# A change to a kernel

A Trainium2 kernel in raw Bass. Each change is traced through the code before it is run; then its result is given, and at the end why.

## The inputs

The reference program's inputs, by name, type and shape:

~~~text
L0_attn_hidden_states: float32 [16, 256, 128]
L0_attn_Wq: float32 [128, 128]
L0_attn_Wk: float32 [128, 128]
L0_attn_Wv: float32 [128, 128]
L0_attn_conv_q: float32 [128, 4]
L0_attn_conv_k: float32 [128, 4]
L0_attn_conv_v: float32 [128, 4]
L0_attn_Wb: float32 [4, 128]
L0_attn_Wmix: float32 [4, 128]
L0_attn_norm_w: float32 [32]
L0_attn_Wo: float32 [128, 128]
L0_ffn_Wq: float32 [128, 128]
L0_ffn_bq: float32 [128]
L0_ffn_Wk: float32 [128, 128]
L0_ffn_bk: float32 [128]
L0_ffn_Wv: float32 [128, 128]
L0_ffn_bv: float32 [128]
L0_ffn_Wo: float32 [128, 128]
L0_ffn_bo: float32 [128]
L0_ffn_gW: float32 [128, 8]
L0_ffn_gb: float32 [8]
L0_ffn_W1: float32 [8, 128, 256]
L0_ffn_b1: float32 [8, 256]
L0_ffn_W2: float32 [8, 256, 128]
L0_ffn_b2: float32 [8, 128]
L0_ffn_ln1_g: float32 [128]
L0_ffn_ln1_b: float32 [128]
L0_ffn_ln2_g: float32 [128]
L0_ffn_ln2_b: float32 [128]
L1_attn_w_in: float32 [128, 512]
L1_attn_conv_w: float32 [256, 1, 4]
L1_attn_conv_b: float32 [256]
L1_attn_w_B: float32 [256, 16]
L1_attn_w_C: float32 [16, 256]
L1_attn_w_out: float32 [256, 128]
L1_ffn_Wg: float32 [8, 128]
L1_ffn_W1: float32 [8, 256, 128]
L1_ffn_W2: float32 [8, 128, 256]
L1_ffn_W3: float32 [8, 256, 128]
L2_attn_w1: float32 [128, 128]
L2_attn_w2: float32 [128, 128]
L2_attn_v: float32 [128, 1]
L2_ffn_centroids: float32 [8, 128]
L2_ffn_ln_g: float32 [128]
L2_ffn_ln_b: float32 [128]
L2_ffn_w1: float32 [8, 128, 512]
L2_ffn_b1: float32 [8, 512]
L2_ffn_w2: float32 [8, 512, 128]
L2_ffn_b2: float32 [8, 128]
L3_attn_pos_embed: float32 [4, 256, 128]
L3_attn_W_Q: float32 [16, 128, 64]
L3_attn_b_Q: float32 [16, 64]
L3_attn_W_K: float32 [16, 128, 64]
L3_attn_b_K: float32 [16, 64]
L3_attn_W_V: float32 [16, 128, 64]
L3_attn_b_V: float32 [16, 64]
L3_attn_W_O: float32 [16, 64, 128]
L3_attn_b_O: float32 [128]
L3_ffn_gate_w: float32 [6, 128]
L3_ffn_gate_b: float32 [6]
L3_ffn_ew1: float32 [6, 128, 128]
L3_ffn_ew2: float32 [6, 128, 128]
L3_ffn_ew3: float32 [6, 128, 128]
L3_ffn_fc1: float32 [128, 128]
L3_ffn_fc2: float32 [128, 128]
L3_ffn_fc3: float32 [128, 128]
~~~

## The kernel

This version passes the check below. Parts that the changes do not touch are left out, as marked.

~~~python
from contextlib import ExitStack, contextmanager
import math
import concourse.bass as bass
import numpy as np
from concourse import mybir
F32 = mybir.dt.float32
BF16 = mybir.dt.bfloat16
I32 = mybir.dt.int32
ALU = mybir.AluOpType
ACT = mybir.ActivationFunctionType
AX = mybir.AxisListType
P = 128
# ... lines 13 to 17 left out
GB = 4
GT = GB * P
GRP = TOK // GT
LN_EPS = 1e-5
@contextmanager
def phase(nc, names, steps=1, spent=()):
    with ExitStack() as ctx:
        sems = [ctx.enter_context(nc.semaphore(n)) for n in names]
        step = ctx.enter_context(nc.Fori(0, steps)) if steps > 1 else 0
        with nc.Block() as block:
            yield block, step, sems
        numbers = sorted(s.num for s in sems + list(spent))
# ... lines 30 to 33 left out
            nc.sync.sem_clear(range(numbers[0], numbers[0] + run))
            numbers = numbers[run:]
        nc.all_engine_barrier()
class Chain:
    def __init__(self, engine, sem):
        self.engine, self.sem, self.count = engine, sem, 0
    def __call__(self, instruction):
        self.count += 1
        instruction.then_inc(self.sem, 1)
        self.engine.wait_ge(self.sem, self.count)
class Memory:
    def __init__(self, nc, ctx):
        self.nc, self.ctx = nc, ctx
    def sb(self, name, shape, dt=F32):
# ... lines 48 to 115 stand in the diff
class Constants:
    def __init__(self, mem):
        self.ident = mem.sb("ident", [P, P])
        self.ones = mem.sb("ones", [P, P])
        self.warm = mem.sb("warm", [P, 1])
        self.triu = mem.sb("triu", [P, P])
        self.minus_half = mem.sb("minus_half", [P, GB])
        self.future = mem.sb("future", [P, P], BF16)
        self.zero = mem.sb("zero", [P, 2, PITCH])
EARLY_ROWS = 4
ROW = D + 16
class State:
    def __init__(self, mem):
        self.x = mem.sb("x_tok", [P, BLK, D])
        self.xn = mem.sb("xn_tok", [P, BLK, D])
        self.xnt = mem.sb("xn_ch", [P, TOK])
# ... lines 132 to 139 left out
def load_table(act, c, func):
    act.activation(c.warm[:, :], c.ones[:, 0:1], func)
def keep_busy(pe, c, bank, count):
    for _ in range(count):
        pe.matmul(bank[:, :], c.ident[:, :], c.ident[:, :], start=True, stop=True)
class Norm:
    def __init__(self, nc, ctx, c, name, src, dst, dst_ch=None, gain=None, shift=None, combined=None, router=None, ready=(), banks=2,
# ... lines 147 to 149 left out
        self.c, self.src, self.dst, self.dst_ch, self.gain, self.shift = c, src, dst, dst_ch, gain, shift
# ... lines 151 to 154 left out
        self.rstd = mem.sb(name + "_rstd", [P, GRP, GB])
        self.bias = mem.sb(name + "_bias", [P, GRP, GB])
        self.norm = mem.sb(name + "_norm", [P, 3, GB, D]) if dst is None else None
# ... lines 158 to 161 left out
        (self.gate_ready, self.stats_ready, self.rstd_ready, self.bias_ready, self.norm_ready, self.gained, self.turned, self.ch_saved,
         self.routed) = self.sems = [ctx.enter_context(nc.semaphore(f"{name}_{n}")) for n in
                                     ("gate_ready", "stats_ready", "rstd_ready", "bias_ready", "norm_ready", "gained", "turned",
                                      "ch_saved", "routed")]
        self.done = self.norm_ready if gain is None else self.gained
    def rows(self, g):
        return slice(g * GB, (g + 1) * GB)
    def out(self, g):
        return self.norm[:, g % 3, :, :] if self.dst is None else self.dst[:, self.rows(g), :]
# ... lines 171 to 174 left out
    def statistics(self, dve, link, g):
# ... lines 176 to 184 left out
    def root(self, pool, link, g):
        pool.wait_ge(self.stats_ready, g + 1)
        r = self.rstd[:, g, :]
        link(pool.tensor_scalar(r, self.mv[:, g, :, 1], LN_EPS, None, ALU.add))
        pool.tensor_tensor(r, r, self.c.minus_half[:, :], ALU.pow).then_inc(self.rstd_ready, 1)
    def centre(self, dve, g):
        dve.wait_ge(self.rstd_ready, g + 1)
        dve.scalar_tensor_tensor(self.bias[:, g, :], self.mv[:, g, :, 0], -1.0, self.rstd[:, g, :], ALU.mult, ALU.mult)\
           .then_inc(self.bias_ready, 1)
    def normalize(self, act, g):
        act.wait_ge(self.bias_ready, g + 1)
        if self.dst is None and g >= 3:
            act.wait_ge(self.turned, g - 2)
        for j in range(GB):
            ins = act.activation(self.out(g)[:, j, :], self.src[:, g * GB + j, :], ACT.Identity, bias=self.bias[:, g, j:j + 1],
                                 scale=self.rstd[:, g, j:j + 1])
        ins.then_inc(self.norm_ready, 1)
    def scale(self, dve, link, g):
        dve.wait_ge(self.norm_ready, g + 1)
# ... lines 204 to 206 left out
    def turn(self, pe, g):
        pe.wait_ge(self.done, g + 1)
        if g >= self.banks:
            pe.wait_ge(self.ch_saved, g - self.banks + 1)
        for j in range(GB):
            ins = pe.transpose(self.pt[g % self.banks][:, j, :], self.out(g)[:, j, :], self.c.ident[:, :])
        ins.then_inc(self.turned, 1)
    def save_ch(self, act, g):
        act.wait_ge(self.turned, g + 1)
        act.activation(self.dst_ch[:, g * GT:(g + 1) * GT], self.pt[g % self.banks][:, :, :].rearrange("p a b -> p (a b)"), ACT.Copy)\
           .then_inc(self.ch_saved, 1)
# ... lines 218 to 234 left out
def layer_norm(nc, c, name, src, dst, dst_ch=None, gain=None, shift=None, combined=None, fetch=(), fetched=None, router=None,
               ready=(), spent=(), landed=None, blank=(), columns=None):
    AHEAD = 2
    with ExitStack() as ctx:
        n = Norm(nc, ctx, c, name, src, dst, dst_ch, gain, shift, combined, router, ready, columns=columns)
        spare = Memory(nc, ctx).psum(name + "_spare", [P, P]) if router is not None else None
        with phase(nc, [name + "_dve_step", name + "_pool_step"], spent=n.sems + list(spent)) as (block, _, (dve_step, pool_step)):
            if fetch:
                @block.sync
                def _(sp):
                    for to, what in fetch:
                        sp.dma_start(to, what).then_inc(fetched, 16)
# ... lines 247 to 264 left out
            def _(pool):
                link = Chain(pool, pool_step)
                for tile in blank:
                    link(pool.memset(tile, 0.0))
                for g in range(GRP):
                    n.root(pool, link, g)
            if dst_ch is not None:
                @block.tensor
                def _(pe):
                    if router is not None:
# ... lines 275 to 277 left out
                        pe.wait_ge(n.rstd_ready, 1)
# ... lines 279 to 287 left out
            def _(act):
                late = AHEAD if gain is not None else 1
                if combined:
                    load_table(act, c, ACT.Silu)
                    for g in range(3):
                        if landed:
                            act.wait_ge(landed[g], 16)
                        n.open_gate(act, g)
                for g in range(GRP + AHEAD):
                    if g < GRP:
                        n.normalize(act, g)
                    if combined and g + 3 < GRP:
                        if landed:
                            act.wait_ge(landed[g + 3], 16)
# ... lines 302 to 304 left out
def norm_and_norm(nc, c, st, second, columns, cent, score, fetch, fetched, ready, ffn, ffn_fetched, landed):
    E = cent.shape[1]
    with ExitStack() as ctx:
# ... lines 308 to 311 left out
        first = mem.sb("n2_first", [P, GRP, GB])
        bias = mem.sb("n2_bias", [P, GRP, GB])
        scaled = mem.sb("n2_scaled", [P, E])
# ... lines 315 to 322 left out
        with phase(nc, names, spent=landed) as (block, _, sems):
            (gate_ready, stats_ready, first_ready, second_ready, bias_ready, norm_ready, turned, ch_saved, cent_ready, offset_ready,
             routed, dve_step, pool_step) = sems
            def rows(g):
                return slice(g * GB, (g + 1) * GB)
            @block.sync
            def _(sp):
                for to, what in fetch:
                    sp.dma_start(to, what).then_inc(fetched, 16)
                for to, what in ffn:
                    sp.dma_start(to, what).then_inc(ffn_fetched, 16)
            @block.vector
            def _(dve):
                link = Chain(dve, dve_step)
                def statistics(g):
# ... lines 338 to 345 left out
                def centre(g):
                    dve.wait_ge(first_ready, g + 1)
                    dve.scalar_tensor_tensor(bias[:, g, :], mv[:, g, :, 0], -1.0, first[:, g, :], ALU.mult, ALU.mult).then_inc(bias_ready, 1)
                for m in range(GRP + 1):
# ... lines 350 to 353 left out
                    if m == 1:
                        dve.wait_ge(*ready)
                        dve.tensor_scalar(scaled[:, :], cent[:, :], columns[:, 0:1], None, ALU.mult).then_inc(cent_ready, 1)
                        dve.tensor_scalar(shifts[:, :], c.ones[:, :], columns[:, 1:2], None, ALU.mult).then_inc(cent_ready, 1)
# ... lines 358 to 366 left out
            def _(pool):
                link = Chain(pool, pool_step)
                def first_root(g):
# ... lines 370 to 372 left out
                    pool.tensor_tensor(r, r, c.minus_half[:, :], ALU.pow).then_inc(first_ready, 1)
                def second_root(g):
# ... lines 375 to 379 left out
                    pool.tensor_tensor(t, t, c.minus_half[:, :], ALU.pow).then_inc(second_ready, 1)
# ... lines 381 to 386 left out
            def _(pe):
                def turn(g):
                    pe.wait_ge(norm_ready, g + 1)
                    if g >= 2:
                        pe.wait_ge(ch_saved, g - 1)
                    for j in range(GB):
                        ins = pe.transpose(pt[g % 2][:, j, :], st.xn[:, g * GB + j, :], c.ident[:, :])
                    ins.then_inc(turned, 1)
# ... lines 395 to 416 left out
            def _(act):
                def open_gate(g):
                    act.wait_ge(landed[g], 16)
# ... lines 420 to 422 left out
                def normalize(g):
                    act.wait_ge(bias_ready, g + 1)
                    for j in range(GB):
                        ins = act.activation(st.xn[:, g * GB + j, :], st.x[:, g * GB + j, :], ACT.Identity, bias=bias[:, g, j:j + 1],
                                             scale=first[:, g, j:j + 1])
                    ins.then_inc(norm_ready, 1)
                def save_ch(g):
                    act.wait_ge(turned, g + 1)
                    act.activation(st.xnt[:, g * GT:(g + 1) * GT], pt[g % 2][:, :, :].rearrange("p a b -> p (a b)"), ACT.Copy)\
                       .then_inc(ch_saved, 1)
# ... lines 433 to 444 left out
def experts(nc, c, st, name, src_ch, w_tok, n_exp, chunks, func, w1, w2, b1=None, w3=None, b2=None, residual=None, ready=(), spent=(),
# ... lines 446 to 451 left out
    with ExitStack() as ctx:
# ... lines 453 to 459 left out
        py = [mem.psum(f"{name}_py{k}", [P, GB, D]) for k in range(2)]
# ... lines 461 to 478 left out
        with phase(nc, [name + "_" + n for n in names], GRP // G, spent=list(spent) + (first.sems + second.sems if closing else [])) as (block, i, sems):
            (h1_ready, h3_ready, act_ready, hidden_ready, y_ready, added, w_ready, wt_ready, wt_saved, bias_ready,
             bias_added, dve_step, pool_step, gate_ready, combined, stored, shifted, prob_ready) = sems
# ... lines 482 to 486 left out
                def _(sp):
                    for to, what in fetch:
                        sp.dma_start(to, what).then_inc(fetched, 16)
            @block.tensor
            def _(pe):
                for sem, count in ready:
                    pe.wait_ge(sem, count)
                def up(u):
# ... lines 495 to 499 left out
                    if gated:
                        pe.matmul(ph3[u % 2][:, :], w3[:, unit, :], x, start=True, stop=True).then_inc(h3_ready, 1)
# ... lines 502 to 517 left out
                def bias(g):
# ... lines 519 to 523 left out
                    ins.then_inc(bias_ready, 1)
# ... lines 525 to 682 left out
                def _(pool):
                    link = Chain(pool, pool_step)
                    for g in range(G):
                        first.root(pool, link, g)
                        second.root(pool, link, g)
            if out is not None:
                @block.sync
                def _(sp):
                    for g in range(G):
                        sp.wait_ge(combined, g + 1)
                        sp.dma_start(out[:, g * GB:(g + 1) * GB, :], st.x[:, g * GB:(g + 1) * GB, :]).then_inc(stored, 16)
                    sp.wait_ge(stored, 16 * G)
CHUNK = 32
HEADS = 4
HD = 32
CPB = P // CHUNK
# ... lines 699 to 702 left out
        self.same = mem.sb("gd_m_same", [P, P])
        self.causal = mem.sb("gd_m_causal", [P, P])
        self.strict = mem.sb("gd_m_strict", [P, CHUNK, CHUNK])
        self.heads = mem.sb("gd_m_heads", [P, HEADS])
# ... lines 707 to 867 left out
            def _(pool):
                pool.memset(eps[:, :], 1e-6).then_inc(set_, 1)
                for t in range(CH):
                    if t >= 2:
                        pool.wait_ge(gates_made, t - 1)
                    pool.tensor_copy(xs[:, t % 2, :].rearrange("p (s i) -> p s i", s=BATCH), x[:, :, t, :]).then_inc(x_ready, 1)
# ... lines 874 to 920 left out
        E, wide, S = self.E, BLK * self.E, len(self.size)
# ... lines 922 to 933 left out
        self.lane, self.first, self.fresh, self.place = (take(wide) for _ in range(4))
        self.seen = early
        self.small = take(BLK)
        by_expert = [take(S * E) for _ in range(4)]
        self.filled, _, self.until, self.base = (t.rearrange("p (s e) -> p s e", e=E) for t in by_expert)
# ... lines 939 to 963 left out
def recur(nc, c, st, m, w_o, norm_w, inv, eps, fetch, fetched, r, gate_b, sent_sems):
    with ExitStack() as ctx:
# ... lines 966 to 979 left out
        py = mem.psum("gr_py", [P, SG, P])
# ... lines 981 to 989 left out
        with nc.allow_non_contiguous_dma(reason="biases beside an expert's weights"), phase(nc, names) as (block, _, sems):
# ... lines 991 to 997 left out
            def rows(n):
                return slice(n * CHUNK, (n + 1) * CHUNK)
# ... lines 1000 to 1011 left out
            def _(pe):
# ... lines 1013 to 1024 left out
                def values(t):
                    pe.wait_ge(in_ready, 3 * t + 2)
                    pe.wait_ge(inv_loaded[t % 2], 16 * CPB * (t // 2 + 1))
# ... lines 1028 to 1041 left out
                def from_state(t):
                    pe.wait_ge(state_saved, CPB * t)
# ... lines 1044 to 1123 left out
            def _(act):
# ... lines 1125 to 1133 left out
                def squares(t):
                    act.wait_ge(mixed, t + 1)
                    act.activation(square[:, :, :], o[:, t % 2, :, :], ACT.Square, scale=HD ** -0.5).then_inc(squared, 1)
                def root(t):
                    act.wait_ge(power_sum, t + 1)
                    act.activation(power[:, t % 2, :], power[:, t % 2, :], ACT.Sqrt, bias=eps[:, 0:1]).then_inc(root_ready, 1)
                def save_back(t):
                    act.wait_ge(back_ready, t + 1)
                    act.activation(by_seq[:, :, t, :], py[:, :, :].rearrange("p g (j i) -> p (g j) i", i=CHUNK), ACT.Copy,
                                   scale=norm_w[:, 0:1]).then_inc(back_saved, 1)
# ... lines 1144 to 1164 left out
            def _(dve):
# ... lines 1166 to 1191 left out
                def scale(t):
                    dve.wait_ge(root_ready, t + 1)
                    link(dve.reciprocal(power[:, t % 2, :], power[:, t % 2, :]))
                    heads = o[:, t % 2, :, :].rearrange("p g (h x) -> p (g h) x", x=HD)
# ... lines 1196 to 1202 left out
                def clear():
# ... lines 1204 to 1208 left out
                def compare():
# ... lines 1210 to 1214 left out
                    for e in range(E):
                        mine = r.prob[:, :, e:e + 1]
# ... lines 1217 to 1342 left out
            def _(pe):
                for n in range(8):
                    for i in range(4):
                        b = 4 * n + i
                        ins = pe.matmul(banks[n][:, i, :], m.q_ch[:, b * P:(b + 1) * P], w_o[:, :], start=True, stop=True)
                    ins.then_inc(out_ready, 1)
            @block.scalar
            def _(act):
                for n in range(0, 8, 2):
                    act.wait_ge(out_ready, n + 1)
                    act.activation(st.s[:, 4 * n:4 * n + 4, :], banks[n][:, :, :], ACT.Copy).then_inc(out_saved_act, 1)
            @block.vector
            def _(dve):
                for n in range(1, 8, 2):
                    dve.wait_ge(out_ready, n + 1)
                    dve.tensor_copy(st.s[:, 4 * n:4 * n + 4, :], banks[n][:, :, :]).then_inc(out_saved_dve, 1)
class HeadState:
    def __init__(self, mem):
        heads, hd, row = 16, 8, 32
# ... lines 1362 to 1369 left out
        self.eighth = mem.sb("l0a_eighth", [P, 4, 4])
        self.first = mem.sb("l0a_first", [P, 4, 4])
        self.own = mem.sb("l0a_own", [P, 4])
        self.v = mem.sb("l0a_v", [P, 2, 2, heads, row])
        self.peak = mem.sb("l0a_peak", [P, 4, 2, 4, row])
    def pairs(self, a):
# ... lines 1376 to 1378 left out
        for s in range(4):
            mine = slice(row * s, row * s + row)
            found += [(self.wo[mine, :], a["L0_ffn_Wo"].rearrange("g d s c -> s (g d) c")[s])]
            for to, name in ((self.bq, "bq"), (self.bk, "bk"), (self.bv, "bv")):
                found.append((to[mine, 0:1], a["L0_ffn_" + name].rearrange("g d s -> (g d) s")[:, s:s + 1]))
        return found
def layers01(nc, c, st, a, landed, band, gathered, scattered, sent_sems, returned):
    E, F = 8, 256
    U = E * F // P
    with ExitStack() as ctx:
        mem = Memory(nc, ctx)
        r = TopTwo(mem, *(nc.dram_tensor("l0x_" + n, (TopTwo.ROWS, D), F32, kind="Internal").ap() for n in ("sent", "made")))
        gw = mem.sb("l0f_gw", [P, E])
        gb = mem.sb("l0f_gb", [P, E])
        columns = mem.sb("l0f_columns", [P, 2])
        heads_fetched, ffn_fetched, x_fetched, gates_fetched = (
            ctx.enter_context(nc.semaphore("l0_" + n)) for n in ("heads_fetched", "ffn_fetched", "x_fetched", "gates_fetched"))
        with ExitStack() as inner:
            mem = Memory(nc, inner)
            w3 = mem.sb("l0_w_qkv", [P, 3, P])
            taps = mem.sb("l0_taps", [P, 3, 4])
            w_gates = mem.sb("l0_w_gates", [P, 2 * HEADS])
            w_o = mem.sb("l0_w_o", [P, D])
            norm_w = mem.sb("l0_norm_w", [P, 1])
# ... lines 1403 to 1417 stand in the diff
                         (columns[:, 0:1], a["L0_ffn_ln1_g"][0:1, :].rearrange("o d -> d o")),
                         (columns[:, 1:2], a["L0_ffn_ln1_b"][0:1, :].rearrange("o d -> d o"))]
                attention16(nc, c, st, m, h, inv, eps, r.flat()[:, 0:CPB * CHUNK * CHUNK].rearrange("p (n b i) -> p n b i", n=CPB, i=CHUNK), heads_fetched,
                            16 * len(fetch), gates, gates_fetched)
            r.scratch(st.g[:, :, :].rearrange("p b d -> p (b d)"))
            layer_norm(nc, c, "l0n1", st.g, st.xn, st.xnt, router=(gw, r.logits, "p b e -> p b e"),
                       ready=((gates_fetched, 16 * len(gates)),), columns=columns)
            ffn = [(r.all[:, :, n * F:(n + 1) * F], a["L0_ffn_" + w].rearrange("p (e f) x -> p e (f x)", f=F // P)) for n, w in enumerate(("W1", "W2"))]
            ffn += [(r.all[:, :, 2 * F + f], a["L0_ffn_b1"].rearrange("p (e f) -> p f e", f=F // P)[:, f, :]) for f in range(F // P)]
            ffn.append((r.all[:, :, 2 * F + F // P:], a["L0_ffn_b2"].unsqueeze(0).to_broadcast([P, E, D])))
            recur(nc, c, st, m, w_o, norm_w, inv, eps, ffn, ffn_fetched, r, gb, sent_sems)
        INNER, STATES, TAPS = 256, 16, 4
        PARTS = INNER // P
# ... lines 1431 to 1434 left out
        next_fetched, next_ffn_fetched = (ctx.enter_context(nc.semaphore("l1_" + n)) for n in ("fetched", "ffn_fetched"))
# ... lines 1436 to 1448 left out
        with ExitStack() as inner:
            mem = Memory(nc, inner)
            norm1 = Norm(nc, inner, c, "norm1", st.x, st.xn, st.xnt, combined=st, router=(next_gw, score, "p b e -> p e b"),
                         ready=(next_ready,), banks=1, borrowed=True)
            sent_experts(nc, c, st, mem, r, columns, (a["L0_ffn_ln2_g"], a["L0_ffn_ln2_b"]), (ffn_fetched, 16 * len(ffn)), sent_sems,
                         a["x"], x_fetched, next_fetch,
                         next_fetched, (w_b[:, :, :], w_c[:, :, :, :]), norm1, returned, spent=[ffn_fetched, x_fetched, gates_fetched])
        mem = Memory(nc, ctx)
        w1, w3 = (r.flat()[:, n * U * P:(n + 1) * U * P].rearrange("p (u x) -> p u x", x=P) for n in range(2))
        w2 = mem.sb("l1f_w2", [P, E1 * H1 // P, D])
        ffn = [(w1[:, :, :], a["L1_ffn_W1"]), (w3[:, :, :], a["L1_ffn_W3"]), (w2[:, :, :], a["L1_ffn_W2"])]
        sent = nc.dram_tensor("l1x_sent", (TOK, D), F32, kind="Internal").ap()
        made = nc.dram_tensor("l1x_made", (TOK, D), F32, kind="Internal").ap()
        layer1(nc, c, st, (w_in, taps, conv_b, w_b, w_c, w_out), next_ready, (w1, w3, w2), ffn, next_ffn_fetched, score, sent, made, band,
               gathered, scattered, landed, [next_fetched, next_ffn_fetched])
def sent_experts(nc, c, st, mem, r, columns, closing, ready, sent_sems, x_in, x_fetched, fetch, fetched, blank, norm1, returned, spent):
    PAIRS = r.tiles // 2
    RING = 4
    F = 2
# ... lines 1468 to 1472 left out
    rows = mem.sb("l0x_rows", [P, RING, 2, D])
    xt = mem.sb("l0x_xt", [P, 3, 2 * P])
    w = mem.sb("l0x_w", [P, RING, 2, r.SIZE])
    bias = w[:, :, :, 2 * F * P:]
# ... lines 1477 to 1481 left out
    rstd = mem.sb("l0x_rstd", [P, GRP + 2, 2, GB])
    centre = mem.sb("l0x_centre", [P, GRP + 2, 2, GB])
    ph, py, pt = banks("ph", 4), banks("py", 2), banks("pt", 2)
# ... lines 1485 to 1487 left out
    with ExitStack() as ctx:
        loaded = [ctx.enter_context(nc.semaphore(f"l0x_loaded{n}")) for n in range(RING)]
        stored = [ctx.enter_context(nc.semaphore(f"l0x_stored{n}")) for n in range(RING)]
        with phase(nc, ["l0x_" + n for n in names], spent=spent + loaded + stored + norm1.sems) as (block, _, sems):
            (turned, xt_saved, w_copied, up_ready, relu_act, relu_dve, y_ready, y_saved, blanked, summed, acc_ready, stats_ready,
             rstd_ready, centre_ready, normed, n_turned, gate_made, gate_taken, dve_step, pool_step) = sems
# ... lines 1494 to 1535 left out
            def _(pe):
                def turn(i):
                    pe.wait_ge(loaded[i % RING], 16 * (i // RING + 1))
                    if i >= 2:
                        pe.wait_ge(xt_saved, i - 1)
                    for j in range(2):
                        ins = pe.transpose(pt[i % 2][:, j, :], rows[:, i % RING, j, :], c.ident[:, :])
                    ins.then_inc(turned, 1)
# ... lines 1544 to 1608 left out
            def _(act):
                def save_xt(i):
                    act.wait_ge(turned, i + 1)
                    act.activation(xt[:, i % 3, :].rearrange("p (j x) -> p j x", j=2), pt[i % 2][:, 0:2, :], ACT.Identity,
                                   bias=columns[:, 1:2], scale=columns[:, 0:1]).then_inc(xt_saved, 1)
                def relu(i):
                    if i >= 2:
                        act.wait_ge(y_ready, i - 1)
                    for j in range(2):
                        if by_act(i, j):
                            act.wait_ge(up_ready, 2 * i + j + 1)
                            for f in range(F):
                                act.activation(hidden[:, i % 2, j, f, :], ph[2 * (i % 2) + j][:, f, :], ACT.Relu,
                                               bias=bias[:, i % RING, j, f:f + 1]).then_inc(relu_act, 1)
                def normalize(g):
                    act.wait_ge(centre_ready, g + 1)
                    for j in range(GB):
                        ins = act.activation(st.g[:, g * GB + j, :], st.g[:, g * GB + j, :], ACT.Identity, bias=centre[:, g, 0, j:j + 1],
                                             scale=rstd[:, g, 0, j:j + 1])
                    ins.then_inc(normed, 1)
                def normalize_next(g):
                    act.wait_ge(centre_ready, g + 3)
                    for j in range(GB):
                        ins = act.activation(st.xn[:, g * GB + j, :], st.x[:, g * GB + j, :], ACT.Identity, bias=centre[:, g + 2, 1, j:j + 1],
                                             scale=rstd[:, g + 2, 1, j:j + 1])
                    ins.then_inc(norm1.norm_ready, 1)
# ... lines 1635 to 1642 left out
                def make_gate(g):
# ... lines 1644 to 1646 left out
                    act.activation(gate_ch[:, g % 2, :], py[1][:, :, :].rearrange("p j x -> p (j x)"), ACT.Silu, bias=norms[:, 1:2],
                                   scale=norms[:, 0:1]).then_inc(gate_made, 1)
# ... lines 1649 to 1658 left out
            def _(dve):
# ... lines 1660 to 1664 left out
                mine = {}
# ... lines 1666 to 1686 left out
                def save_y(i):
# ... lines 1688 to 1690 left out
                    dve.tensor_tensor(y[:, i % RING, :, :], py[i % 2][:, 0:2, :], bias[:, i % RING, :, F:], ALU.add).then_inc(y_saved, 1)
# ... lines 1692 to 1705 left out
                def statistics(g):
# ... lines 1707 to 1716 left out
                def centring(x):
                    dve.wait_ge(rstd_ready, x + 3)
# ... lines 1719 to 1755 left out
            def _(pool):
# ... lines 1757 to 1767 left out
                def all_stored(pairs):
                    for n in range(RING):
                        pool.wait_ge(stored[n], 16 * len(range(n, pairs, RING)))
                def root(x):
                    pool.wait_ge(stats_ready, x + 3)
                    part = sides(x)
                    v = rstd[:, x + 2, part, :]
                    link(pool.tensor_scalar(v, moments[:, x + 2, part, :, 1], LN_EPS, None, ALU.add))
                    half = c.minus_half[:, :].unsqueeze(1).to_broadcast([P, part.stop - part.start, GB])
                    pool.tensor_tensor(v, v, half, ALU.pow).then_inc(rstd_ready, 1)
# ... lines 1778 to 1797 left out
def attention16(nc, c, st, m, h, inv, eps, at, fetched, count, gates, gates_fetched):
    HEADS, HD, ROW = 16, 8, 32
    QUADS = HEADS // 4
# ... lines 1801 to 1803 left out
    LAG = 5
# ... lines 1805 to 1831 left out
    with ExitStack() as ctx:
        mem = Memory(nc, ctx)
        wq, wk, wv, wo, bq, bk, bv, bo, own, v, peak = h.wq, h.wk, h.wv, h.wo, h.bq, h.bk, h.bv, h.bo, h.own, h.v, h.peak
# ... lines 1835 to 1852 left out
        with phase(nc, names, spent=[fetched]) as (block, _, sems):
# ... lines 1854 to 1861 left out
            def _(sp):
                for t in range(CH):
                    sp.dma_start(mine(t), lanes(t)).then_inc(tri_loaded, 16)
                for to, what in gates:
                    sp.dma_start(to, what).then_inc(gates_fetched, 16)
                sp.wait_ge(inverted, 1)
                for t in range(CH):
                    sp.dma_start(lanes(t), mine(t)).then_inc(tri_stored, 16)
                sp.wait_ge(tri_stored, 16 * CH)
# ... lines 1871 to 2042 left out
                def normalize(n):
                    b, s = n // QUADS, n % QUADS
                    got = px[:, 1, :].rearrange("p (t g c) -> p t g c", t=2, g=4)
                    link(dve.reciprocal(recip[:, n % 2, :, :], got[:, :, :, HD]))
                    to = zn[:, b % 2, :, :].rearrange("p t (g x) -> p t g x", g=4)[:, :, :, HD * s:HD * s + HD]
                    return dve.tensor_tensor(to, got[:, :, :, 0:HD], recip[:, n % 2, :, :].unsqueeze(3).to_broadcast([P, 2, 4, HD]), ALU.mult)
# ... lines 2049 to 2087 left out
def layer1(nc, c, st, w, ready, w_ffn, fetch, fetched, score, sent, made, band, gathered, scattered, landed, spent):
# ... lines 2089 to 2092 left out
    E, T, ROUNDS, V = 8, 3, 12, 5
# ... lines 2094 to 2102 left out
        w1, w3, w2 = w_ffn
# ... lines 2104 to 2112 left out
        own = mem.sb("l1c_own", [P, E + 1])
# ... lines 2114 to 2124 left out
        base = mem.sb("l1c_base", [P, E, T + 1])
# ... lines 2126 to 2128 left out
        part = mem.sb("l1c_part", [P, E])
# ... lines 2130 to 2132 left out
        seen = mem.sb("l1c_seen", [P, E, BLK])
# ... lines 2134 to 2142 left out
        rows = mem.sb("l1x_rows", [P, 2, GB, D])
# ... lines 2144 to 2155 left out
        py = mem.psum("l1x_py", [P, GB, D])
# ... lines 2157 to 2163 left out
        with phase(nc, names, spent=spent) as (block, _, sems):
# ... lines 2165 to 2311 left out
                def turn(e):
                    pe.wait_ge(gathered[e], 16 * GB)
                    if e >= 1:
                        pe.wait_ge(xt_saved, e)
                    for j in range(GB):
                        ins = pe.transpose(pt[:, j, :], rows[:, e % 2, j, :], c.ident[:, :])
                    ins.then_inc(turned, 1)
# ... lines 2319 to 2626 left out
def layer2_mix_and_choose(nc, c, st, band, w1, w2, v, ready, scores, chosen, slot, second, src_tok, sent, made, n_exp, count, spent, early):
# ... lines 2628 to 2633 left out
    LAG = 8
# ... lines 2635 to 2641 left out
    T = WAYS - 1
# ... lines 2643 to 2664 left out
        own = mem.sb("l2c_own", [P, 1])
# ... lines 2666 to 2671 left out
        base = mem.sb("l2c_base", [P, T + 1])
# ... lines 2673 to 2677 left out
        part = mem.sb("l2c_part", [P, 1])
# ... lines 2679 to 2681 left out
        before = mem.sb("l2c_before", [P, BLK + 1])
        one = mem.sb("l2c_one", [P, n_exp * BLK])
        need = mem.sb("l2c_need", [P, 1])
        seen = mem.sb("l2s_seen", [P, n_exp, BLK])
        lane = mem.sb("l2s_lane", [P, n_exp])
        first = mem.sb("l2s_first", [P, n_exp])
# ... lines 2688 to 2713 left out
        with phase(nc, names, spent=spent) as (block, _, sems):
# ... lines 2715 to 3051 left out
def layers23(nc, c, st, a, out, landed, band, returned, last_sent, last_brought):
    E, F = 8, 512
    U = E * F // P
    sent = nc.dram_tensor("l2x_sent", (TOK, ROW), F32, kind="Internal").ap()
    made = nc.dram_tensor("l2x_made", (TOK, D), F32, kind="Internal").ap()
    with ExitStack() as ctx:
# ... lines 3058 to 3065 left out
        fetched, ffn_fetched = (ctx.enter_context(nc.semaphore("l2_" + n)) for n in ("fetched", "ffn_fetched"))
# ... lines 3067 to 3086 left out
        NEXT, HEADS, HD = 6, 16, 64
# ... lines 3088 to 3122 left out
def layer3_attention(nc, c, st, w, ready, fetch, fetched, spent, logits, gate_b, r, sent_sems):
    HEADS, HD = 16, 64
# ... lines 3125 to 3131 left out
        for what, n, at in PLAN:
# ... lines 3133 to 3177 left out
            def _(sp):
                for to, what in fetch:
                    sp.dma_start(to, what).then_inc(fetched, 16)
                empty = r.sent.rearrange("(p r) d -> p (r d)", p=P)
                for n in starts:
                    size = min(4 * D, long - n)
                    sp.dma_start(empty[:, n:n + size], nothing[:, 0:size]).then_inc(cleared, 16)
# ... lines 3185 to 3264 left out
                def turn(m):
                    pe.wait_ge(prob_ready, 2 * m + 2)
                    if m >= 1:
                        pe.wait_ge(turned_saved, m)
                    for h in range(2):
                        for j in range(3):
                            ins = pe.transpose(pt[:, h, j * P:(j + 1) * P], prob[:, m % 4, h, j * P:(j + 1) * P], c.ident[:, :])
                    ins.then_inc(turn_ready, 1)
# ... lines 3273 to 3507 left out
        py = [inner.enter_context(nc.psum_tensor(f"l2x_py{n}", [P, GB, D], F32)) for n in range(2)]
        loads = [f"l2x_loaded{e}" for e in range(EARLY_ROWS, E)]
        def rows(e):
            return st.early_rows(e) if e < EARLY_ROWS else later[:, (e - EARLY_ROWS) * GB:(e - EARLY_ROWS + 1) * GB, :]
# ... lines 3512 to 3515 left out
            def _(sp):
                for e in range(EARLY_ROWS, E):
                    part = sent[e * GT:(e + 1) * GT, :].rearrange("(b p) d -> p b d", p=P)
                    sp.dma_start(rows(e), part).then_inc(loaded[e], 16)
                for there in returned:
                    sp.wait_ge(there, 16 * BLK // 2)
                for g in range(GRP):
                    part = made[g * GT:(g + 1) * GT, :].rearrange("(b p) d -> p b d", p=P)
                    sp.dma_start(st.g[:, g * GB:(g + 1) * GB, :], part).then_inc(arrived[g], 16)
            @block.gpsimd
            def _(pool):
                for e in range(E):
                    pool.wait_ge(y_saved, e + 1)
                    for j in range(GB):
                        token = rows(e)[:, j, D:D + 1].bitcast(I32)
                        pool.indirect_dma_start(made[:, :], bass.IndirectOffsetOnAxis(token, 0), y[:, e % 2, j, :], None, compute_op=ALU.add)\
                            .then_inc(returned[e % 2], 16)
# ... lines 3533 to 3535 left out
                def turn(e):
                    pe.wait_ge(loaded[e], 16)
                    if e >= 2:
                        pe.wait_ge(xt_saved, e - 1)
                    for j in range(GB):
                        ins = pe.transpose(pt[e % 2][:, j, :], rows(e)[:, j, 0:D], c.ident[:, :])
                    ins.then_inc(turned, 1)
# ... lines 3543 to 3598 left out
def last_experts(nc, c, st, r, units, ready, spent, sent_sems, returned, out):
    PAIRS = r.tiles // 2
    RING = 4
# ... lines 3602 to 3607 left out
        rows = mem.sb("l3x_rows", [P, RING, 2, D])
# ... lines 3609 to 3617 left out
        pt, p1, p3, py = banks("pt"), banks("p1"), banks("p3"), banks("py")
# ... lines 3619 to 3654 left out
                def turn(i):
                    pe.wait_ge(loaded[i % RING], 16 * (i // RING + 1))
                    if i >= 2:
                        pe.wait_ge(xt_saved, i - 1)
                    for j in range(2):
                        ins = pe.transpose(pt[i % 2][:, j * P:(j + 1) * P], rows[:, i % RING, j, :], c.ident[:, :])
                    ins.then_inc(turned, 1)
# ... lines 3662 to 3827 left out
        c, st = Constants(mem), State(mem)
        landed = [ctx.enter_context(nc.semaphore(f"l1_landed{g}")) for g in range(GRP)]
# ... lines 3830 to 3842 left out
def rows(b, n=128):
    return np.broadcast_to(b, (n,) + b.shape)
# ... lines 3845 to 3922 left out
~~~

## The check

Each version is built for the chip and then run in the instruction-level simulator with its race detector on. The run must end, and the outputs must be finite and agree with the reference within bounds. A version can fail by a data race, a semaphore race, a deadlock, NaN or inf, wrong values, a read of memory that it has not written, or a refusal by the build. The simulator fills memory that was never written with NaN and refuses most reads of bytes that still belong to an earlier tile.

## Change 1, to the kernel above

~~~diff
--- before.py
+++ after.py
@@ -48,68 +48,125 @@
         return self.ctx.enter_context(self.nc.sbuf_tensor(name, shape, dt))
     def psum(self, name, shape, dt=F32):
         return self.ctx.enter_context(self.nc.psum_tensor(name, shape, dt))
-def opening(nc, c, m, h, pairs):
-    with phase(nc, ["filled", "cut", "zero", "same", "clear", "loaded_sp", "loaded_act"]) as (block, _, sems):
-        filled, cut, zero, same, clear, loaded_sp, loaded_act = sems
-        @block.sync
-        def _(sp):
-            mine = pairs[0::2]
-            for dst, src in mine:
-                sp.dma_start(dst, src).then_inc(loaded_sp, 16)
-            sp.wait_ge(loaded_sp, 16 * len(mine))
-        @block.scalar
-        def _(act):
-            mine = pairs[1::2]
-            for dst, src in mine:
-                act.dma_start(dst, src).then_inc(loaded_act, 16)
-            act.wait_ge(loaded_act, 16 * len(mine))
-        @block.gpsimd
-        def _(pool):
-            pool.memset(c.ident[:, :], 0.0).then_inc(filled, 1)
-            pool.memset(c.ones[:, :], 1.0).then_inc(filled, 1)
-            pool.memset(c.minus_half[:, :], -0.5).then_inc(filled, 1)
-            pool.memset(c.triu[:, :], 1.0).then_inc(filled, 1)
-            pool.memset(c.future[:, :], 0.0).then_inc(filled, 1)
-            pool.memset(c.zero[:, :, :], 0.0).then_inc(filled, 1)
-            pool.wait_ge(filled, 6)
-            pool.affine_select(out=c.ident[:, :], in_=c.ident[:, :], compare_op=ALU.not_equal, fill=1.0,
-                               base=0, pattern=[[-1, P]], channel_multiplier=1).then_inc(cut, 1)
-            pool.affine_select(out=c.triu[:, :], in_=c.triu[:, :], compare_op=ALU.is_gt, fill=0.0,
-                               base=0, pattern=[[1, P]], channel_multiplier=-1).then_inc(cut, 1)
-            pool.affine_select(out=c.future[:, :], in_=c.future[:, :], compare_op=ALU.is_ge, fill=-1e5,
-                               base=0, pattern=[[-1, P]], channel_multiplier=1).then_inc(cut, 1)
-            pool.memset(m.same[:, :], 0.0).then_inc(zero, 1)
-            pool.memset(m.causal[:, :], 0.0).then_inc(zero, 1)
-            pool.memset(m.heads[:, :], 0.0).then_inc(zero, 1)
-            pool.memset(m.strict[:, :, :], 1.0).then_inc(zero, 1)
-            pool.wait_ge(zero, 4)
-            for n in range(CPB):
-                part = slice(n * CHUNK, (n + 1) * CHUNK)
-                pool.memset(m.same[part, part], 1.0).then_inc(same, 1)
-                pool.memset(m.causal[part, part], 1.0).then_inc(same, 1)
-                pool.memset(m.heads[part, n:n + 1], 1.0).then_inc(same, 1)
-            pool.wait_ge(same, 3 * CPB)
-            pool.affine_select(out=m.causal[:, :], in_=m.causal[:, :], compare_op=ALU.is_ge, fill=0.0,
-                               base=0, pattern=[[1, P]], channel_multiplier=-1).then_inc(cut, 1)
-            pool.affine_select(out=m.strict[:, :, :], in_=m.strict[:, :, :], compare_op=ALU.is_gt, fill=0.0,
-                               base=0, pattern=[[-1, CHUNK], [1, CHUNK]], channel_multiplier=0).then_inc(cut, 1)
-            pool.memset(h.v[:, :, :, :, :], 1.0).then_inc(clear, 1)
-            pool.memset(h.peak[:, :, :, :, :], 0.0).then_inc(clear, 1)
-            pool.memset(h.eighth[:, :, :], 1.0).then_inc(clear, 1)
-            pool.wait_ge(clear, 3)
-            pool.affine_select(out=h.eighth[:, :, :], in_=h.eighth[:, :, :], compare_op=ALU.is_ge, fill=0.0,
-                               base=0, pattern=[[-32, 4], [-8, 4]], channel_multiplier=1).then_inc(cut, 1)
-            pool.wait_ge(cut, 6)
-            pool.affine_select(out=h.eighth[:, :, :], in_=h.eighth[:, :, :], compare_op=ALU.is_ge, fill=0.0,
-                               base=7, pattern=[[32, 4], [8, 4]], channel_multiplier=-1).then_inc(cut, 1)
-            pool.wait_ge(cut, 7)
-            pool.tensor_tensor(h.own[:, :], h.eighth[:, 0, :], h.eighth[:, 1, :], ALU.add).then_inc(cut, 1)
-            for n in range(2, 4):
-                pool.wait_ge(cut, 6 + n)
-                pool.tensor_tensor(h.own[:, :], h.own[:, :], h.eighth[:, n, :], ALU.add).then_inc(cut, 1)
-            pool.affine_select(out=h.first[:, :, :], in_=h.eighth[:, :, :], compare_op=ALU.is_ge, fill=0.0,
-                               base=0, pattern=[[32, 4], [8, 4]], channel_multiplier=-1).then_inc(cut, 1)
-            pool.wait_ge(cut, 11)
+def opening(nc, c, m, h, st, x, pairs):
+    LAG = 2
+    BY_ACT = 3
+    with ExitStack() as ctx:
+        n = Norm(nc, ctx, c, "norm0", st.x, st.xn, st.xnt)
+        landed = [ctx.enter_context(nc.semaphore(f"x_landed{g}")) for g in range(GRP)]
+        names = ["filled", "cut", "zero", "same", "clear", "loaded_sp", "loaded_act", "scaled", "norm0_dve_step", "norm0_pool_step"]
+        with phase(nc, names, spent=n.sems + landed) as (block, _, sems):
+            filled, cut, zero, same, clear, loaded_sp, loaded_act, scaled, dve_step, pool_step = sems
+            @block.sync
+            def _(sp):
+                for g in range(0, GRP, 2):
+                    sp.dma_start(st.x[:, n.rows(g), :], x[:, n.rows(g), :]).then_inc(landed[g], 16)
+                mine = pairs[0::2]
+                for dst, src in mine:
+                    sp.dma_start(dst, src).then_inc(loaded_sp, 16)
+                sp.wait_ge(loaded_sp, 16 * len(mine))
+            @block.scalar
+            def _(act):
+                def normalize(g):
+                    act.wait_ge(n.bias_ready, g + 1)
+                    for j in range(BY_ACT):
+                        ins = act.activation(n.out(g)[:, j, :], st.x[:, g * GB + j, :], ACT.Identity, bias=n.bias[:, g, j:j + 1],
+                                             scale=n.rstd[:, g, j:j + 1])
+                    ins.then_inc(n.norm_ready, 1)
+                for g in range(1, GRP, 2):
+                    act.dma_start(st.x[:, n.rows(g), :], x[:, n.rows(g), :]).then_inc(landed[g], 16)
+                mine = pairs[1::2]
+                for dst, src in mine:
+                    act.dma_start(dst, src).then_inc(loaded_act, 16)
+                act.wait_ge(filled, 3)
+                load_table(act, c, ACT.Identity)
+                for g in range(GRP + 1):
+                    if g < GRP:
+                        normalize(g)
+                    if g >= 1:
+                        n.save_ch(act, g - 1)
+                act.wait_ge(loaded_act, 16 * len(mine))
+            @block.vector
+            def _(dve):
+                link = Chain(dve, dve_step)
+                def normalize(g):
+                    dve.wait_ge(n.bias_ready, g + 1)
+                    for j in range(BY_ACT, GB):
+                        ins = dve.tensor_scalar(n.out(g)[:, j, :], st.x[:, g * GB + j, :], n.rstd[:, g, j:j + 1], n.bias[:, g, j:j + 1],
+                                                ALU.mult, ALU.add)
+                    ins.then_inc(scaled, 1)
+                for g in range(GRP + LAG):
+                    if g < GRP:
+                        dve.wait_ge(landed[g], 16)
+                        n.statistics(dve, link, g)
+                    if 0 <= g - 1 < GRP:
+                        n.centre(dve, g - 1)
+                    if g >= LAG:
+                        normalize(g - LAG)
+            @block.tensor
+            def _(pe):
+                pe.wait_ge(cut, 1)
+                for g in range(GRP):
+                    pe.wait_ge(scaled, g + 1)
+                    n.turn(pe, g)
+            @block.gpsimd
+            def _(pool):
+                link = Chain(pool, pool_step)
+                pool.memset(c.ident[:, :], 0.0).then_inc(filled, 1)
+                pool.memset(c.minus_half[:, :], -0.5).then_inc(filled, 1)
+                pool.memset(c.ones[:, :], 1.0).then_inc(filled, 1)
+                pool.wait_ge(filled, 3)
+                pool.affine_select(out=c.ident[:, :], in_=c.ident[:, :], compare_op=ALU.not_equal, fill=1.0,
+                                   base=0, pattern=[[-1, P]], channel_multiplier=1).then_inc(cut, 1)
+                n.root(pool, link, 0)
+                pool.memset(c.triu[:, :], 1.0).then_inc(filled, 1)
+                pool.memset(c.future[:, :], 0.0).then_inc(filled, 1)
+                n.root(pool, link, 1)
+                pool.memset(c.zero[:, :, :], 0.0).then_inc(filled, 1)
+                pool.wait_ge(filled, 6)
+                pool.affine_select(out=c.triu[:, :], in_=c.triu[:, :], compare_op=ALU.is_gt, fill=0.0,
+                                   base=0, pattern=[[1, P]], channel_multiplier=-1).then_inc(cut, 1)
+                n.root(pool, link, 2)
+                pool.affine_select(out=c.future[:, :], in_=c.future[:, :], compare_op=ALU.is_ge, fill=-1e5,
+                                   base=0, pattern=[[-1, P]], channel_multiplier=1).then_inc(cut, 1)
+                pool.memset(m.same[:, :], 0.0).then_inc(zero, 1)
+                pool.memset(m.causal[:, :], 0.0).then_inc(zero, 1)
+                pool.memset(m.heads[:, :], 0.0).then_inc(zero, 1)
+                n.root(pool, link, 3)
+                pool.memset(m.strict[:, :, :], 1.0).then_inc(zero, 1)
+                pool.wait_ge(zero, 4)
+                n.root(pool, link, 4)
+                pool.wait_ge(n.rstd_ready, 5)
+                for k in range(CPB):
+                    part = slice(k * CHUNK, (k + 1) * CHUNK)
+                    pool.memset(m.same[part, part], 1.0).then_inc(same, 1)
+                    pool.memset(m.causal[part, part], 1.0).then_inc(same, 1)
+                    pool.memset(m.heads[part, k:k + 1], 1.0).then_inc(same, 1)
+                pool.wait_ge(same, 3 * CPB)
+                n.root(pool, link, 5)
+                pool.affine_select(out=m.causal[:, :], in_=m.causal[:, :], compare_op=ALU.is_ge, fill=0.0,
+                                   base=0, pattern=[[1, P]], channel_multiplier=-1).then_inc(cut, 1)
+                pool.memset(h.peak[:, :, :, :, :], 0.0).then_inc(clear, 1)
+                n.root(pool, link, 6)
+                pool.memset(h.eighth[:, :, :], 1.0).then_inc(clear, 1)
+                n.root(pool, link, 7)
+                pool.affine_select(out=m.strict[:, :, :], in_=m.strict[:, :, :], compare_op=ALU.is_gt, fill=0.0,
+                                   base=0, pattern=[[-1, CHUNK], [1, CHUNK]], channel_multiplier=0).then_inc(cut, 1)
+                pool.memset(h.v[:, :, :, :, :], 1.0).then_inc(clear, 1)
+                pool.wait_ge(clear, 3)
+                pool.affine_select(out=h.eighth[:, :, :], in_=h.eighth[:, :, :], compare_op=ALU.is_ge, fill=0.0,
+                                   base=0, pattern=[[-32, 4], [-8, 4]], channel_multiplier=1).then_inc(cut, 1)
+                pool.wait_ge(cut, 6)
+                pool.affine_select(out=h.eighth[:, :, :], in_=h.eighth[:, :, :], compare_op=ALU.is_ge, fill=0.0,
+                                   base=7, pattern=[[32, 4], [8, 4]], channel_multiplier=-1).then_inc(cut, 1)
+                pool.wait_ge(cut, 7)
+                pool.tensor_tensor(h.own[:, :], h.eighth[:, 0, :], h.eighth[:, 1, :], ALU.add).then_inc(cut, 1)
+                for k in range(2, 4):
+                    pool.wait_ge(cut, 6 + k)
+                    pool.tensor_tensor(h.own[:, :], h.own[:, :], h.eighth[:, k, :], ALU.add).then_inc(cut, 1)
+                pool.affine_select(out=h.first[:, :, :], in_=h.eighth[:, :, :], compare_op=ALU.is_ge, fill=0.0,
+                                   base=0, pattern=[[32, 4], [8, 4]], channel_multiplier=-1).then_inc(cut, 1)
+                pool.wait_ge(cut, 11)
 WINDOW = 16
 BEFORE = (WINDOW - 1) // 2
 PITCH = SEQ + WINDOW
@@ -1403,15 +1460,14 @@
             inv = mem.sb("gr_inv", [P, 2, HEADS, SG, P])
             eps = mem.sb("gr_eps", [P, 1])
             m = DeltaState(nc, mem, st)
-            pairs = [(st.x[:, :, :], a["x"]), (w3[:, 0, :], a["L0_attn_Wq"]), (w3[:, 1, :], a["L0_attn_Wk"]),
+            pairs = [(w3[:, 0, :], a["L0_attn_Wq"]), (w3[:, 1, :], a["L0_attn_Wk"]),
                      (w3[:, 2, :], a["L0_attn_Wv"]), (w_gates[:, 0:HEADS], a["L0_attn_Wb"]), (w_gates[:, HEADS:], a["L0_attn_Wmix"]),
                      (w_o[:, :], a["L0_attn_Wo"]), (norm_w[:, :], a["L0_attn_norm_w"])]
             for n, name in enumerate(("q", "k", "v")):
                 pairs.append((taps[:, n, :], a["L0_attn_conv_" + name]))
             with ExitStack() as first:
                 h = HeadState(Memory(nc, first))
-                opening(nc, c, m, h, pairs)
-                layer_norm(nc, c, "norm0", st.x, st.xn, st.xnt)
+                opening(nc, c, m, h, st, a["x"], pairs)
                 fetch = h.pairs(a)
                 project(nc, c, st, m, w3, taps, w_gates, fetch, heads_fetched, r.sent)
                 gates = [(gw[:, :], a["L0_ffn_gW"]), (gb[:, :], a["L0_ffn_gb"]),
~~~

### Trace

1. Hunks in order.
- Hunk 1, `opening`: takes in the `norm0` layer norm. New: `Norm` buffers (`rstd`, `bias`, `mv`, `pt` banks), semaphores `x_landed{g}`, `scaled`, `norm0_dve_step`, `norm0_pool_step`. SP loads even groups of `st.x`, ACT odd groups. ACT normalises `j` = 0..2, DVE `j` = 3. PE turns. Pool interleaves `n.root` 0..7 with the constants.
- Hunk 2, `layers01`: `st.x` leaves `pairs`, the `layer_norm(... "norm0" ...)` call goes, `opening` gets `st` and `a["x"]`.

2. Sizes. `GRP` comes from lines left out. The passing code has `for n in range(8)` with `st.s[:, 4 * n:4 * n + 4, :]`, which gives 32 blocks and GRP = 8. That matches eight `n.root` calls, g = 0..7.

3. Loads of x. Each group is one DMA with its own `landed[g]`, and DVE runs `dve.wait_ge(landed[g], 16)` before `n.statistics`. Does ACT read `st.x` ordered after the load? ACT waits `bias_ready` ≥ g+1, which follows `rstd_ready`, `stats_ready` and `landed[g]`. The chain closes it. All eight `landed` are waited before the clear. The weight loads end on `sp.wait_ge(loaded_sp, 16 * len(mine))` and `act.wait_ge(loaded_act, 16 * len(mine))`, both full counts. `pairs` now has 10 entries, 5 per queue.

4. `filled`. Three memsets raise it to 3, then `pool.wait_ge(filled, 3)`. Later increments come from `triu`, `future`, `zero` (4, 5, 6). The new waiter is `act.wait_ge(filled, 3)`, before `load_table` reads `c.ones[:, 0:1]`. Can increment 4 stand in for one of the first three? Pool issues the `triu` memset only after its own `wait_ge(filled, 3)`, so the value 3 can only be the first three. `minus_half` is covered by the same pool wait before root 0. `pool.wait_ge(filled, 6)` is the full count before the `triu` and `future` selects.

5. `cut`. Increments in order: ident 1, triu 2, future 3, causal 4, strict 5, eighth 6, eighth 7, own 8, 9, 10, first 11. The new waiter is `pe.wait_ge(cut, 1)`, meant for the ident select. Can the triu select's increment meet it? Pool never waits on `cut` itself between the two. The Trainium skill, GPSIMD Engine Reference, says consecutive Pool instructions are no barrier between the Q7 cores, each core going in order. Between the two selects stand `link(pool.tensor_scalar(...))` of roots 0 and 1 and `wait_ge(filled, 6)`. These are waits on later full-partition Pool instructions. Each core finishes its share of the ident select before those, so ident is done before the triu select issues. The order holds by that per-core order rather than by a wait on `cut`.

6. The tail of `cut` is unchanged: `wait_ge(cut, 6)` with six issued, 7 with seven, then `6 + k` = 8 and 9 with eight and nine issued, and 11 at the end. Each is the full count at that point. `clear` has peak, eighth, v, and then `wait_ge(clear, 3)`. `zero` has four memsets and `wait_ge(zero, 4)`; `same` has 12 = `3 * CPB`. The strict select follows `wait_ge(zero, 4)`.

7. `rstd_ready`. Pool raises it once per root with `pool.tensor_tensor(r, r, ..., ALU.pow)`. Can root g+1's increment meet `dve.wait_ge(self.rstd_ready, g + 1)`? Root g+1's pow issues only after its own linked add has completed, and that add follows root g's pow on every core. The memsets after root 4 cover 32 partitions only, and `pool.wait_ge(n.rstd_ready, 5)` stands before them, so all five roots have completed there. Those memsets overwrite parts of `m.same`, `m.causal`, `m.heads`, already ordered by `zero` = 4.

8. DVE loop, g = 0..9. Trip 0: stats 0. Trip 1: stats 1, centre 0. Trip 2: stats 2, centre 1, normalize 0. Trip 5: stats 5, centre 4, normalize 3. Trip 8: centre 7, normalize 6. Trip 9: normalize 7. `bias_ready` ends at 8, `scaled` at 8. The same-engine read of `n.bias` is closed by `dve.wait_ge(n.bias_ready, g + 1)`. One point needs a closer look. On trip 2, centre 1 is issued before `wait_ge(bias_ready, 1)`, so increment 2 may be in flight. Both increments come from DVE, whose queue the Trainium skill, PSUM — Partial Sum Buffer, calls strict FIFO. Centre 1 also issued only after the linked statistics of trip 2. A value of 1 therefore means centre 0. The body of `statistics` is left out.

9. Operands. `dve.tensor_scalar(out, st.x, rstd, bias, ALU.mult, ALU.add)` has two fp32 pointer scalars of one dtype, all in SBUF from partition 0. It computes x·rstd + bias, the same as ACT's `scale`/`bias` form up to rounding. `range(BY_ACT, GB)` is j = 3 only. ACT writes blocks 4g..4g+2 of `st.xn` and DVE block 4g+3, which are disjoint. `load_table` writes `c.warm`, which nothing here reads.

10. PE. For group g: `scaled` ≥ g+1, then `turn` waits `self.done`, which is `norm_ready` since `gain is None`. Both writers of `out(g)` are covered. Bank reuse with `banks=2`: g = 2 waits `ch_saved` ≥ 1, g = 7 waits ≥ 6, so `pt[1]` is free after save 5. `save_ch(g)` waits `turned` ≥ g+1 and reads `pt[g % 2]` while PE writes the other tensor. Each is 4 × 128 fp32 = 2 KiB. ACT's loop saves g = 0..7 on trips 1..8.

11. Deadlock? Root g needs stats g. DVE stats g follows centre g−2, which needs root g−2, earlier on Pool. ACT: normalize g, then save g−1 needs turn g−1, which needs normalize g−1 (done), `scaled` ≥ g from DVE (independent of ACT's loop) and save g−3 (done). PE's `cut` ≥ 1 comes before root 0. Pool's `rstd_ready` ≥ 5 needs only its own root 4. No cycle forms.

12. Removed pieces. The barrier between the old `opening` and `norm0` ordered ident, minus_half, ones and x. These are replaced by `cut` ≥ 1, `filled` ≥ 3 and `landed`. The end-of-phase barrier still precedes `project`. `names` and `spent=n.sems + landed` together clear all new semaphores, and the clearing loop walks runs of numbers. Live here are 9 + 8 + 10 semaphores plus outer ones, whose total is left out. `Norm` buffers were allocated in this same scope before, so space does not grow.

13. Weighing. No unordered access and no wait cycle was found. The riskiest new access is PE's read of `c.ident` behind `pe.wait_ge(cut, 1)`, a partial count on a semaphore that reaches 11. It is closed by the linked waits in `n.root(pool, link, 0)` and `pool.wait_ge(filled, 6)` before the second increment. A semaphore race is the remaining possible failure, below a pass. The forecast is a pass.

Verdict before the run: it passes the check (chance of passing: 77 in 100).

### Result

The version passed the check.

## Why change 1 passed

A near version failed with a data race:

~~~text
RaceCondition: Serialization hazard (Pool instruction with Q7 core 2 writing SBUF partitions 32-47 then Pool instruction with Q7 core 0 writing SBUF partitions 32-47): the earlier instruction is Pool instruction #28 and engine Pool is only synchronized with Pool instructions through #27 when the current instruction issues; two Q7 cores both reading, or both writing, the same 16 SBUF partitions at the same time can corrupt data and hang the Pool engine (seen on trn2 hardware). Make the Pool engine wait for the earlier instruction's completion before it issues the current one.
Earlier instruction:
[cut]
~~~

From that version to this one:

~~~diff
--- before.py
+++ after.py
@@ -137,4 +137,5 @@
                 pool.wait_ge(zero, 4)
                 n.root(pool, link, 4)
+                pool.wait_ge(n.rstd_ready, 5)
                 for k in range(CPB):
                     part = slice(k * CHUNK, (k + 1) * CHUNK)
@@ -142,6 +143,6 @@
                     pool.memset(m.causal[part, part], 1.0).then_inc(same, 1)
                     pool.memset(m.heads[part, k:k + 1], 1.0).then_inc(same, 1)
+                pool.wait_ge(same, 3 * CPB)
                 n.root(pool, link, 5)
-                pool.wait_ge(same, 3 * CPB)
                 pool.affine_select(out=m.causal[:, :], in_=m.causal[:, :], compare_op=ALU.is_ge, fill=0.0,
                                    base=0, pattern=[[1, P]], channel_multiplier=-1).then_inc(cut, 1)
~~~

The weakest place is the Pool queue, where the change puts the 128-partition `n.root` instructions next to the 32-partition memsets on `part = slice(k * CHUNK, (k + 1) * CHUNK)`. The message gives the rule: two Q7 cores reading, or writing, the same 16 SBUF partitions at once is a hazard, so the earlier Pool instruction must complete first. It holds for the partitions, even across different tensors. Cores count from the operand's start partition, so for k = 1 core 0 writes partitions 32-47, which core 2 serves in a full-partition instruction.

In the near version the unlinked `pool.tensor_tensor(r, r, ..., ALU.pow)` of root 4 stood before the loop with no wait. Counting the Pool compute instructions printed in the block, root 4's add is the 22nd and its pow the 23rd; the message's #27 and #28 are five higher, an offset the printed code does not explain. The pattern fits all the same: the linked add is the last instruction waited for, and the pow right after it is the only full-partition instruction not waited for before the loop. The later instruction is likely `pool.memset(m.same[part, part], 1.0)` at k = 1. `pool.wait_ge(n.rstd_ready, 5)` closes this: five roots, five increments.

`pool.wait_ge(same, 3 * CPB)` moved ahead of `n.root(pool, link, 5)` closes the reverse pair, all 12 memsets before root 5; that fault alone was not run. In the old `opening`, `pool.wait_ge(zero, 4)` and `pool.wait_ge(same, 3 * CPB)` directly enclosed the loop.

On a chip. No chip run of this version is shown, and a pass in the simulator leaves that open.

The trace in hindsight. Steps 6 and 7 held the deciding waits, but for an incomplete reason. Step 7 quoted `pool.wait_ge(n.rstd_ready, 5)` before the 32-partition memsets yet never named the hazard of two cores on the same partitions. Step 6 counted `same` = 12 without noting that the wait must precede root 5. Step 13 ranked `pe.wait_ge(cut, 1)` as riskiest; the run shows the checker accepts it. Step 2 inferred GRP = 8; step 8 rested on the left-out `statistics`; steps 10 and 12 on the left-out `pt` shape, `Norm` allocations and clearing loop.

To carry over. When Pool instructions are interleaved so that a full-partition one neighbours one whose operand starts at another partition, check for a wait on the earlier one's completion on both sides, even where the tensors differ.
